# A change to a kernel

A Trainium2 kernel in raw Bass. Each change is traced through the code before it is run; then its result is given, and at the end why.

## The inputs

From the reference program:

~~~python
kernel_name = 'mk_gnn_preln_d4_gnn_r32_513a4c'
~~~

The reference program's inputs, by name, type and shape:

~~~text
x: float32 [3125, 128]
src: int32 [53125]
dst: int32 [53125]
edge_attr_128: float32 [53125, 128]
L0_gnn_Wq_w: float32 [128, 128]
L0_gnn_Wq_b: float32 [128]
L0_gnn_Wk_w: float32 [128, 128]
L0_gnn_Wk_b: float32 [128]
L0_gnn_Wv_w: float32 [128, 128]
L0_gnn_Wv_b: float32 [128]
L0_gnn_We_w: float32 [128, 128]
L0_gnn_We_b: float32 [128]
L0_gnn_a_w: float32 [1, 128]
L0_gnn_a_b: float32 [1]
L1_gnn_W: float32 [3, 128, 128]
L1_gnn_a_src: float32 [3, 128]
L1_gnn_a_dst: float32 [3, 128]
L1_gnn_b: float32 [3, 128]
L2_gnn_high_atts: float32 [1, 128]
L2_gnn_diff_atts: float32 [1, 128]
L3_gnn_W1: float32 [3, 128, 128]
L3_gnn_b1: float32 [3, 128]
L3_gnn_gamma: float32 [3, 128]
L3_gnn_beta: float32 [3, 128]
L3_gnn_bn_mean: float32 [3, 128]
L3_gnn_bn_var: float32 [3, 128]
L3_gnn_W2: float32 [3, 128, 128]
L3_gnn_b2: float32 [3, 128]
~~~

## The kernel

This version passes the check below. Parts that the changes do not touch are left out, as marked.

~~~python
import numpy as np
import concourse.bass as bass
from concourse import mybir
from contextlib import ExitStack
fp32 = mybir.dt.float32
bf16 = mybir.dt.bfloat16
fp16 = mybir.dt.float16
i32 = mybir.dt.int32
ALU = mybir.AluOpType
ACT = mybir.ActivationFunctionType
AX = mybir.AxisListType
N = 3125
E = 53125
D = 128
P = 128
# ... lines 16 to 23 left out
ET = E // EP
CT_TILES = 3
SUPER = P * CT_TILES
NSUP = -(-E // SUPER)
TAIL = E - (NSUP - 1) * SUPER
WIN = 32
# ... lines 30 to 37 left out
def build(nc, T, out, stop=99):
    ctx = ExitStack()
    with ctx:
# ... lines 41 to 48 left out
        def sb(scope, name, shape, dt):
            return scope.enter_context(nc.sbuf_tensor(name, shape, dt))
# ... lines 51 to 54 left out
        s_dram = nc.dram_tensor("s_dram", (NSUP * SUPER,), fp32, kind="Internal").ap()
# ... lines 56 to 75 left out
        def layernorm_relu(step, dve, x, h, sq, st, done, last):
            step(nc.vector.tensor_reduce(st[:, 0, :], x[:, :, :], AX.X, ALU.add))
            step(nc.vector.tensor_scalar(st[:, 1, :], st[:, 0, :], 1.0 / D, None, ALU.mult))
            for b0, b1 in HALVES:
                nc.vector.tensor_tensor(h[:, b0:b1, :], x[:, b0:b1, :], st[:, 1, b0:b1].unsqueeze(2).broadcast_to([P, b1 - b0, D]),
# ... lines 81 to 88 left out
            for b0, b1 in HALVES:
                ins = nc.vector.scalar_tensor_tensor(h[:, b0:b1, :], h[:, b0:b1, :], 0.0, st[:, 1, b0:b1].unsqueeze(2).broadcast_to([P, b1 - b0, D]),
# ... lines 91 to 93 left out
        def square_and_root(act, h, sq, st, done):
            for n, (b0, b1) in enumerate(HALVES):
                act.wait_ge(done["centred"], n + 1)
                nc.scalar.activation(sq[:, b0:b1, :], h[:, b0:b1, :], ACT.Square).then_inc(done["squared"], 1)
# ... lines 98 to 101 left out
        def tables(src_i, dst_i, win_i):
            XD = D + 1
            QKV = 3 * D + 2
            with ExitStack() as s:
# ... lines 106 to 123 left out
                full = NSUP - 1
# ... lines 125 to 130 left out
                with nc.Block() as block:
                    @block.sync
                    def _(sp):
# ... lines 134 to 137 left out
                        for b, to in (("L0_gnn_Wq_b", brow[:, 0:D]), ("L0_gnn_Wk_b", brow[:, XD:XD + D]), ("L0_gnn_Wv_b", brow[:, 2 * XD:QKV]), ("L0_gnn_We_b", bias_e[:, :])):
                            sp.dma_start(to, T[b].unsqueeze(0).broadcast_to([P, D])).then_inc(w_in, 16)
                        sp.dma_start(a_row[:, :], T["L0_gnn_a_w"].broadcast_to([P, D])).then_inc(w_in, 16)
                        sp.dma_start(a_col[:, :], T["L0_gnn_a_w"].rearrange("o d -> d o"), allow_slow_non_contiguous=True).then_inc(w_in, 16)
                        sp.dma_start(a_bias[:, :], T["L0_gnn_a_b"].unsqueeze(0).broadcast_to([P, 1])).then_inc(w_in, 16)
                        sp.wait_ge(edge_pad, 2)
                        for name, to in (("src", src_i), ("dst", dst_i)):
# ... lines 145 to 148 left out
                            sp.dma_start(to[rows:rows + 1, full, 0:left], v[m + rows * CT_TILES:E].unsqueeze(0)).then_inc(idx_in, 16)
                        sp.dma_start(win_i[0:1, :], T["dst"][0:full * SUPER + 1:SUPER].unsqueeze(0),
# ... lines 151 to 168 left out
                    def _(act):
# ... lines 170 to 173 left out
                        nc.scalar.activation(wT[:, D:2 * XD:XD], pQ[:, 1, 0:2], ACT.Copy, scale=-SLOPE).then_inc(w_sb, 1)
# ... lines 175 to 180 left out
                    def _(dve):
# ... lines 182 to 190 left out
                        step(nc.vector.tensor_tensor_reduce(out=bias_e[:, :], in0=brow[:, 0:D], in1=a_row[:, :], scale=1.0, scalar=0.0, op0=ALU.mult, op1=ALU.add,
                                                            accum_out=brow[:, D:XD]))
                        step(nc.vector.tensor_tensor_reduce(out=bias_e[:, :], in0=brow[:, XD:XD + D], in1=a_row[:, :], scale=1.0, scalar=a_bias[:, 0:1], op0=ALU.mult,
# ... lines 194 to 196 left out
                        for g in range(NG):
# ... lines 198 to 201 left out
                            nc.vector.tensor_tensor(slots[g % 2], pQ[:, :, 0:QKV], brow[:, :].unsqueeze(1).broadcast_to([P, GB, QKV]), ALU.add).then_inc(q_sb, 1)
# ... lines 203 to 222 left out
        def edges(src_i, dst_i, win_i, flag):
            NT = NSUP * CT_TILES
# ... lines 225 to 228 left out
            NQ = -(-NSUP // QUAD)
# ... lines 230 to 233 left out
            FAR = 1e30
            with ExitStack() as s:
                iota = sb(s, "e_iota", [P, NB * WIN], fp16)
                key = sb(s, "e_key", [P, NSUP, CT_TILES], fp32)
                lo = sb(s, "e_lo", [P, NSUP, CT_TILES], fp32)
                win_p = sb(s, "e_wp", [P, NQ], fp32)
                win_f = sb(s, "e_wf", [P, NQ * QUAD + 1], fp32)
# ... lines 241 to 246 stand in the diff
                linear = sb(s, "e_lin", [P, 2, CT_TILES], fp32)
                q_rows = sb(s, "e_q", [P, RING, CT_TILES, XD], fp32)
                dst_row = sb(s, "e_drow", [P, QW], i32)
                dst_oh = sb(s, "e_doh", [P, 2, CT_TILES, P], fp32)
                masked = sb(s, "e_mask", [P, CT_TILES, P], fp32)
                k_win = sb(s, "e_kwin", [P, 2, XD], fp32)
                weT = sb(s, "e_weT", [P, XD], fp32)
# ... lines 254 to 257 left out
                found = sb(s, "e_found", [P, 2, NB * WIN], bf16)
# ... lines 259 to 262 left out
                dstf = q_rows[:, :, :, :].rearrange("p a t d -> p (a t d)")[:, 0:NT].rearrange("p (s j) -> p s j", s=NSUP)
                tmp = e_in[:, 1, :, :, :].rearrange("p a t d -> p (a t d)")[:, 0:NT].rearrange("p (s j) -> p s j", s=NSUP)
                NR = NQ * QUAD
                line = q_rows[:, :, :, :].rearrange("p a t d -> p (a t d)")[0:1, :]
                row = lambda k, n=1: line[:, k * NR:(k + n) * NR]
                unit = line[:, 12 * NR:12 * NR + 2 * P - WIN]
                value = eT[:, 0, 0:4 * NQ].rearrange("p (t h) -> p t h", t=4)
                win_lo, win_hi = eT[:, 1, 0:NQ], eT[:, 1, NQ:2 * NQ]
                win_int = eT[:, 1, 2 * NQ:3 * NQ].bitcast(i32)
                hi_value = key_oh[:, :, :].rearrange("p t n -> p (t n)").bitcast(fp32)[:, 0:NQ * NB].rearrange("p (h b) -> p h b", h=NQ)
                node_oh = e_in[:, :, :, :, :].rearrange("p a b t d -> p (a b t d)")[:, 0:10 * P].rearrange("p (t h n) -> p t h n", t=2, h=5)
                pC = pb(s, "e_pC", [P, 2048])
# ... lines 275 to 281 stand in the diff
                d_ready = sem("e_d_ready")
                k_ready = [sem(f"e_k_ready{p}") for p in range(2)]
                q_first = [sem(f"e_q_first{p}") for p in range(RING)]
                q_ready = [sem(f"e_q_ready{p}") for p in range(RING)]
                step = Chain("e_dve", nc.vector)
                full = NSUP - 1
                rows = TAIL // CT_TILES
                left = TAIL - rows * CT_TILES
                e_rows = T["edge_attr_128"]
                e_view = e_rows[0:full * SUPER, :].rearrange("(s p j) d -> p s j d", p=P, j=CT_TILES)
                s_view = s_dram[0:NSUP * SUPER].rearrange("(s p j) -> p s j", p=P, j=CT_TILES)
                quad = lambda k: slice(k * WIN, (k + 1) * WIN)
                def groups_of(h):
                    return range(h * QUAD, min((h + 1) * QUAD, NSUP))
# ... lines 296 to 298 left out
                for g in range(NSUP):
# ... lines 300 to 305 left out
                assert len(place) == len(turns) == NSUP + NQ
                def bank(kind, n):
                    return pT[place[kind, n] % 2]
                def wait_bank(pe, kind, n):
                    at = place[kind, n]
                    if at >= 2:
                        what, x = turns[at - 2]
                        pe.wait_ge(S["eT_ready" if what == "T" else "least"], x + 1)
                with nc.Block() as block:
                    @block.sync
                    def _(sp):
                        sp.dma_start(weT[:, 0:D], T["L0_gnn_We_w"]).then_inc(S["w_in"], 16)
                        sp.dma_start(a_row[:, :], T["L0_gnn_a_w"].broadcast_to([P, D])).then_inc(S["w_in"], 16)
# ... lines 319 to 324 left out
                        def load_tail(i):
# ... lines 326 to 329 left out
                            sp.dma_start(e_in[rows:rows + 1, i % 2, 0, 0:left, :], e_rows[m + rows * CT_TILES:E, :].unsqueeze(0)
                                         ).then_inc(e_ready[i % 2], 16)
                        def load_quad(h):
                            if h:
                                sp.wait_ge(S["doh_ready"], h)
                            for k, g in enumerate(groups_of(h)):
                                n = min(SUPER, E - g * SUPER)
                                sp.dma_start(dst_row[quad(k), 0:n], T["dst"][g * SUPER:g * SUPER + n].unsqueeze(0).broadcast_to([WIN, n])).then_inc(d_ready, 16)
                            if h >= 2:
                                sp.wait_ge(S["mm_done"], (h - 1) * QUAD)
# ... lines 340 to 347 left out
                        for i in range(2, NSUP // 2 + 1):
                            if i < NSUP // 2:
# ... lines 350 to 354 left out
                        with sp.If(sp.value_load(flag[0:1, 0:1], min_val=0, max_val=1) > 0):
                            sp.wait_ge(S["wide"], NQ)
                            sp.dma_start(s_view, scores[:, 0:NT].rearrange("p (s j) -> p s j", j=CT_TILES)).then_inc(S["out"], 16)
                            sp.wait_ge(S["out"], 16)
                            sp.dma_start(scores[0:EP, :], s_dram[0:E].rearrange("(p j) -> p j", p=EP)).then_inc(S["back"], 16)
                            sp.wait_ge(S["back"], 16)
                    @block.gpsimd
                    def _(pool):
                        nc.gpsimd.memset(ones_row[:, :], 1.0).then_inc(S["const"], 1)
                        nc.gpsimd.iota(part[:, :], pattern=[[1, 1]], base=0, channel_multiplier=1,
                                       allow_small_or_imprecise_dtypes=True).then_inc(S["const"], 1)
                        nc.gpsimd.iota(iota[:, :], pattern=[[1, NB * WIN]], base=0, channel_multiplier=0,
# ... lines 367 to 384 left out
                        with pool.If(general > 0):
                            for g in range(NSUP):
                                if g >= RING:
                                    pool.wait_ge(S["added"], g - RING + 1)
# ... lines 389 to 391 left out
                        with pool.If(general < 1):
                            for g in range(NSUP):
                                if g >= RING:
                                    pool.wait_ge(S["added"], g - RING + 1)
                                gather(g, q_table, src_i, q_ready, ALU.bypass)
                    @block.scalar
                    def _(act):
                        act.wait_ge(S["we_tr"], 1)
                        act.wait_ge(S["w_col"], 1)
                        nc.scalar.activation(weT[:, 0:D], pT[0][:, 0:D], ACT.Copy).then_inc(S["we_sb"], 1)
                        nc.scalar.activation(weT[:, D:XD], pT[1][:, 0:1], ACT.Copy, scale=-SLOPE).then_inc(S["we_sb"], 1)
                        def turned(g):
                            act.wait_ge(S["tr_done"], g + 1)
# ... lines 405 to 410 stand in the diff
                            nc.scalar.activation(v, v, ACT.Exp, scale=-1.0, bias=nmz[:, 0, h:h + 1], accum_out=nmz[:, 1, h:h + 1]).then_inc(S["expo"], 1)
                        def copy_found(g):
                            act.wait_ge(S["oh_used"], CT_TILES * (g + 1))
                            if g >= 2:
                                act.wait_ge(S["stored"], g - 1)
                            for a, (b0, b1) in enumerate(HB):
                                o = (g % 2) * 1024 + a * 512
                                ins = nc.scalar.activation(found[:, g % 2, b0 * WIN:b1 * WIN], pC[:, o:o + (b1 - b0) * WIN], ACT.Copy)
                            ins.then_inc(S["found"], 1)
                        def relu(g):
                            act.wait_ge(S["added"], g + 1)
                            if g >= 2:
                                act.wait_ge(S["dot_done"], g - 1)
                            v = pZ[g % 2][:, 0:XW].rearrange("p (j d) -> p j d", j=CT_TILES)
# ... lines 425 to 433 stand in the diff
                            if g >= 8 and g % QUAD == 0:
                                exponentials(g // QUAD - 2)
                        exponentials(NQ - 1)
                        with act.If(act.value_load(flag[0:1, 0:1], min_val=0, max_val=1) < 1):
                            act.wait_ge(S["row_a"], 1)
                            nc.scalar.activation(row(8, 4), row(8, 4), ACT.Exp).then_inc(S["row_e"], 1)
                    @block.vector
                    def _(dve):
                        nc.vector.memset(win_f[:, NSUP:NQ * QUAD + 1], -4.0 * NP)
                        step(nc.vector.tensor_copy(win_f[0:1, 0:NSUP], win_i[0:1, :]))
                        step(nc.vector.tensor_scalar(win_f[0:1, 0:NSUP], win_f[0:1, 0:NSUP], float(NP - WIN), None, ALU.min))
                        nc.vector.tensor_copy(win_i[0:1, :], win_f[0:1, 0:NSUP]).then_inc(S["prep"], 1)
# ... lines 446 to 448 left out
                        step(nc.vector.tensor_copy(lo[:, :, :], tmp.bitcast(i32)))
                        step(nc.vector.tensor_copy(key[:, :, :], src_i[:, :, :]))
                        step(nc.vector.tensor_tensor(key[:, :, :], key[:, :, :], lo[:, :, :], ALU.subtract))
# ... lines 452 to 458 left out
                        for k in range(QUAD):
                            ins = nc.vector.tensor_tensor(is_last[quad(k), :], win_p[quad(k), :], win_f[quad(k), k + 1:NQ * QUAD + 1:QUAD], ALU.is_equal)
                        step(ins)
                        step(nc.vector.tensor_scalar(small[:, 2:3], part[:, :], 0.0, None, ALU.not_equal))
                        step(nc.vector.tensor_scalar(keep[:, :], is_last[:, :], 0.0, small[:, 2:3], ALU.is_equal, ALU.mult))
                        step(nc.vector.tensor_tensor(tmp, dstf, win_f[:, 0:NSUP].unsqueeze(2).broadcast_to([P, NSUP, CT_TILES]), ALU.subtract))
                        step(nc.vector.tensor_tensor(key[:, :, :], key[:, :, :], tmp, ALU.add))
                        good = eT[:, :, :].rearrange("p a n -> p (a n)")[:, 0:NT].rearrange("p (s j) -> p s j", s=NSUP)
# ... lines 467 to 479 left out
                        nc.vector.scalar_tensor_tensor(win_p[:, :], flag[:, 0:1].broadcast_to([P, NQ]), -2.0 * NP, win_p[:, :],
# ... lines 481 to 483 left out
                        step(nc.vector.tensor_scalar(a_row[:, :], a_row[:, :], SLOPE - 1.0, None, ALU.mult))
                        def make_dst_oh(h):
                            dve.wait_ge(d_ready, 16 * min((h + 1) * QUAD, NSUP))
                            if h >= 2:
                                dve.wait_ge(S["mm_done"], (h - 1) * QUAD)
                            if h == NQ - 1:
                                nc.vector.memset(dst_row[quad(NSUP - 1 - h * QUAD), TAIL:QW], -1).then_inc(S["tail"], 1)
# ... lines 491 to 501 stand in the diff
                                dve.wait_ge(S["oh_used"], n - KS + 1)
                            nc.vector.tensor_scalar(key_oh[:, n % KS, :], iota[:, :], key[:, g, k:k + 1], None, ALU.is_equal).then_inc(S["key_ready"], 1)
                        def store(g):
                            at = dve.value_load(win_i[0:1, g:g + 1], min_val=0, max_val=NP - WIN)
                            dve.wait_ge(S["found"], g + 1)
                            if g:
                                dve.wait_ge(S["stored"], g)
                            v = counts[:, :, bass.ds(at, WIN)]
                            nc.vector.tensor_tensor(v, v, found[:, g % 2, :].rearrange("p (b w) -> p b w", w=WIN), ALU.add).then_inc(S["stored"], 1)
                        def dots(g):
                            dve.wait_ge(S["relu"], g + 1)
                            for k in range(CT_TILES):
                                v = z[:, g % 2, k, :]
                                ins = nc.vector.tensor_tensor_reduce(out=v, in0=v, in1=a_row[:, :], scale=1.0, scalar=linear[:, g % 2, k:k + 1], op0=ALU.mult, op1=ALU.add,
                                                                     accum_out=scores[:, g * CT_TILES + k:g * CT_TILES + k + 1])
                            ins.then_inc(S["dot_done"], 1)
                        def widen(h):
                            dve.wait_ge(S["dot_done"], min((h + 1) * QUAD, NSUP))
                            if h:
                                dve.wait_ge(S["expo"], h)
                            v = scores[:, h * QUAD * CT_TILES:(h + 1) * QUAD * CT_TILES].rearrange("p (k j) -> p j k", k=QUAD)
                            nc.vector.tensor_copy(masked[:, :, :].rearrange("p j (k w) -> p j k w", k=QUAD),
                                                  v.unsqueeze(3).broadcast_to([P, CT_TILES, QUAD, WIN])).then_inc(S["wide"], 1)
                        def least(h):
                            dve.wait_ge(S["doh_ready"], h + 1)
                            dve.wait_ge(S["spread"], h + 1)
                            v = masked[:, :, :].rearrange("p j q -> p (j q)")
                            nc.vector.tensor_scalar(masked[:, :, :], dst_oh[:, h % 2, :, :], 1.0, -FAR, ALU.subtract, ALU.mult).then_inc(S["penalty"], 1)
                            dve.wait_ge(S["penalty"], h + 1)
                            nc.vector.tensor_tensor_reduce(out=v, in0=v, in1=bank("B", h)[:, 0:QW], scale=1.0, scalar=4 * FAR, op0=ALU.add, op1=ALU.min,
                                                           accum_out=nmz[:, 0, h:h + 1]).then_inc(S["least"], 1)
# ... lines 533 to 539 stand in the diff
                                store(g - 1)
                            if g < NSUP:
                                make_key(g, 2)
                            if LAG <= g:
                                dots(g - LAG)
                            if (g - LAG) % QUAD == QUAD - 1 and g > LAG:
                                widen((g - LAG) // QUAD)
                            if g >= 7 and g % QUAD == 3:
                                least(g // QUAD - 1)
# ... lines 549 to 551 left out
                        least(NQ - 1)
                        with dve.If(dve.value_load(flag[0:1, 0:1], min_val=0, max_val=1) > 0):
                            dve.wait_ge(S["back"], 16)
                            nc.vector.tensor_scalar(scores[0:EP, :], scores[0:EP, :], -1.0, None, ALU.mult)
                        with dve.If(dve.value_load(flag[0:1, 0:1], min_val=0, max_val=1) < 1):
                            end = Chain("e_end", nc.vector)
                            nm, zz = nmz[:, 0, :], nmz[:, 1, :]
                            dve.wait_ge(S["expo"], NQ)
                            end(nc.vector.scalar_tensor_tensor(zz, nm, 0.1 * FAR, zz, ALU.is_lt, ALU.mult))
                            nc.vector.tensor_tensor(value[:, 0:2, :], nmz[:, :, :], is_last[:, :].unsqueeze(1).broadcast_to([P, 2, NQ]), ALU.mult).then_inc(S["ends"], 1)
# ... lines 562 to 572 left out
                            end(nc.vector.tensor_scalar(row(1), step_row, 0.0, None, ALU.is_equal))
# ... lines 574 to 603 left out
                            end(nc.vector.tensor_scalar(row(1), row(1), 0.0, None, ALU.is_equal))
# ... lines 605 to 608 left out
                            end(nc.vector.tensor_tensor(hi_value, win_hi.unsqueeze(2).broadcast_to([P, NQ, NB]), iota[:, 0:NB].unsqueeze(1).broadcast_to([P, NQ, NB]),
                                                        ALU.is_equal))
                            nc.vector.tensor_tensor(hi_value, hi_value, value[:, 3, :].unsqueeze(2).broadcast_to([P, NQ, NB]), ALU.mult).then_inc(S["hi"], 1)
                            for n in range(NQ // 5):
                                if n >= 2:
                                    dve.wait_ge(S["node_mm"], n - 1)
                                nc.vector.tensor_tensor(node_oh[:, n % 2, :, :], iota[:, 0:P].unsqueeze(1).broadcast_to([P, 5, P]),
                                                        win_lo[:, n * 5:n * 5 + 5].unsqueeze(2).broadcast_to([P, 5, P]), ALU.is_equal).then_inc(S["node_oh"], 1)
# ... lines 617 to 619 left out
                    def _(pe):
# ... lines 621 to 624 left out
                        nc.tensor.matmul(pT[1][:, 0:1], weT[:, 0:D], a_col[:, :], start=True, stop=True).then_inc(S["w_col"], 1)
# ... lines 626 to 632 left out
                        def add_rows(g):
                            pe.wait_ge(q_ready[g % RING], (g // RING + 1) * 16 * CT_TILES)
                            nc.tensor.matmul(pZ[g % 2][:, 0:XW], ident[:, :], q_rows[:, g % RING, :, :].rearrange("p t d -> p (t d)"), start=False, stop=True,
                                             skip_group_check=True).then_inc(S["added"], 1)
                        def spread(h):
                            wait_bank(pe, "B", h)
                            pe.wait_ge(S["wide"], h + 1)
                            for j in range(CT_TILES):
                                ins = nc.tensor.matmul(bank("B", h)[:, j * P:(j + 1) * P], masked[:, j, :], ident[:, :], start=True, stop=True)
                            ins.then_inc(S["spread"], 1)
                        for kind, g in turns:
                            if kind == "B":
                                spread(g)
# ... lines 646 to 652 left out
                            pe.wait_ge(S["lo_ready"], g + 1)
                            if g >= 2:
                                pe.wait_ge(S["found"], g - 1)
                            for k in range(CT_TILES):
                                n = g * CT_TILES + k
                                pe.wait_ge(S["key_ready"], n + 1)
                                for a, (b0, b1) in enumerate(HB):
                                    o = (g % 2) * 1024 + a * 512
                                    ins = nc.tensor.matmul(pC[:, o:o + (b1 - b0) * WIN], lo_oh[:, g % 2, k, :], key_oh[:, n % KS, b0 * WIN:b1 * WIN],
                                                           start=(k == 0), stop=(k == CT_TILES - 1), skip_group_check=True)
                                ins.then_inc(S["oh_used"], 1)
                            pe.wait_ge(S["eT_ready"], g + 1)
                            pe.wait_ge(S["doh_ready"], g // QUAD + 1)
                            if g % QUAD == 0:
                                pe.wait_ge(k_ready[g // QUAD % 2], quad_loads(g // QUAD))
                            if g >= 2:
                                pe.wait_ge(S["relu"], g - 1)
# ... lines 670 to 675 left out
                            ins.then_inc(S["mm_done"], 1)
                            if g:
                                add_rows(g - 1)
                            if g == NSUP - 1:
# ... lines 680 to 701 left out
                general_counts(flag, iota, key, lo, src_i, dst_i, q_rows, e_in, dst_oh, key_oh, lo_oh, small, pC, HB)
        def general_counts(flag, iota, key, lo, src_i, dst_i, z, e_in, zeros, key_oh, lo_oh, small, pC, HB):
            NT = NSUP * CT_TILES
            hi, dstf = (z[:, k:k + 2, :, :].rearrange("p a t d -> p (a t d)")[:, 0:NT] for k in (0, 2))
            rel, good = (e_in[:, k, :, :, :].rearrange("p a t d -> p (a t d)")[:, 0:NT] for k in (0, 1))
            keys, los, srcs, dsts = (t[:, :, :].rearrange("p s j -> p (s j)") for t in (key, lo, src_i, dst_i))
            start = small[:, 2:3]
            zero = zeros[:, 0, :, :].rearrange("p j q -> p (j q)").bitcast(bf16)
            S = {n: sem(f"c_{n}") for n in ("made", "used", "zeroed", "stored", "own")}
# ... lines 711 to 713 left out
            with nc.Block() as block:
                @block.vector
                def _(dve):
                    with dve.If(dve.value_load(flag[0:1, 0:1], min_val=0, max_val=1) > 0):
# ... lines 718 to 728 left out
                        with dve.Fori(0, NP // GWIN) as w:
# ... lines 730 to 740 left out
                            with dve.Fori(0, GROUPS) as t:
                                dve.wait_ge(S["used"], w * GROUPS + t + 1)
                                for n in range(SLOTS):
                                    nc.vector.tensor_scalar(lo_oh[:, 0, n, :], iota[:, 0:P], los[:, bass.ds(t * SLOTS + n, 1)], None, ALU.is_equal)
                                    ins = nc.vector.tensor_scalar(key_oh[:, n, 0:NB * GWIN], iota[:, 0:NB * GWIN], keys[:, bass.ds(t * SLOTS + n, 1)], None, ALU.is_equal)
# ... lines 746 to 750 left out
                            ins.then_inc(S["stored"], 1)
                @block.tensor
                def _(pe):
                    with pe.If(pe.value_load(flag[0:1, 0:1], min_val=0, max_val=1) > 0):
                        pe.wait_ge(S["zeroed"], 1)
                        pe.sem_inc(S["stored"], 1)
                        with pe.Fori(0, NP // GWIN) as w:
                            pe.wait_ge(S["stored"], w + 1)
# ... lines 759 to 761 left out
                            with pe.Fori(0, GROUPS) as t:
                                pe.wait_ge(S["made"], w * GROUPS + t + 1)
                                for n in range(SLOTS):
                                    for a, (b0, b1) in enumerate(HB):
                                        ins = nc.tensor.matmul(pC[:, a * 512:a * 512 + (b1 - b0) * GWIN], lo_oh[:, 0, n, :],
                                                               key_oh[:, n, b0 * GWIN:b1 * GWIN], start=False, stop=True, skip_group_check=True)
                                ins.then_inc(S["used"], 1)
        def edge_softmax(hN, flag):
            HC = 25
            LS = 5
            with ExitStack() as s:
# ... lines 773 to 782 left out
                lo = sb(s, "s_lo", [P, ET], fp32)
                hi = sb(s, "s_hi", [P, ET], fp32)
                iota = sb(s, "s_iota", [P, P], fp16)
                iota25 = sb(s, "s_iota25", [P, NB], fp32)
                alpha = sb(s, "s_alpha", [P, 3, ET], bf16)
                lo_oh = sb(s, "s_lo_oh", [P, 2, LS, P], bf16)
# ... lines 789 to 798 left out
                hi_ready, lo_ready, hist = sem("s_hi_ready"), sem("s_lo_ready"), sem("s_hist")
# ... lines 800 to 802 left out
                with nc.Block() as block:
                    @block.sync
                    def _(sp):
                        with sp.If(sp.value_load(flag[0:1, 0:1], min_val=0, max_val=1) > 0):
                            sp.wait_ge(pad, 1)
                            sp.dma_start(dst_i[0:EP, 1:ET + 1], T["dst"].rearrange("(p j) -> p j", p=EP)).then_inc(idx_in, 16)
                            sp.dma_start(dst_i[1:EP, 0:1], T["dst"][ET - 1:E - ET:ET].unsqueeze(1), allow_slow_non_contiguous=True).then_inc(idx_in, 16)
                            sp.dma_start(dst_i[0:EP - 1, ET + 1:ET + 2], T["dst"][ET:E:ET].unsqueeze(1), allow_slow_non_contiguous=True).then_inc(idx_in, 16)
                    @block.gpsimd
                    def _(pool):
                        with pool.If(pool.value_load(flag[0:1, 0:1], min_val=0, max_val=1) > 0):
                            nc.gpsimd.iota(iota[:, :], pattern=[[1, P]], base=0, channel_multiplier=0,
                                           allow_small_or_imprecise_dtypes=True).then_inc(const, 1)
                            nc.gpsimd.iota(iota25[:, :], pattern=[[1, NB]], base=0, channel_multiplier=0,
                                           allow_small_or_imprecise_dtypes=True).then_inc(const, 1)
                            def weigh(i, par):
                                v = slice(0, EP)
                                pool.wait_ge(own, i + 1)
                                for k in range(3):
                                    ins = nc.gpsimd.tensor_tensor(hi_al[v, par, :, k, :], hi_oh[v, par, :, :],
                                                                  alpha[v, k, bass.ds(i * HC, HC)].unsqueeze(2).broadcast_to([EP, HC, NB]), ALU.mult)
# ... lines 824 to 830 left out
                    def _(dve):
                        with dve.If(dve.value_load(flag[0:1, 0:1], min_val=0, max_val=1) > 0):
# ... lines 833 to 837 left out
                            step(nc.vector.tensor_tensor(link[v, :], dstF[v, 0:ET + 1], dstF[v, 1:ET + 2], ALU.is_equal))
# ... lines 839 to 842 left out
                            for n, (back, kind) in enumerate(passes):
                                o = bwd if back else fwd
                                data = val[v, 0:ET]
                                gate = (pen if kind == "max" else link)[v, 1:ET + 1] if back else (pen if kind == "max" else link)[v, 0:ET]
                                dest = o[v, :]
                                if back:
# ... lines 849 to 852 left out
                                step(nc.vector.tensor_copy(col[v, 0:1], o[v, 0:1] if back else o[v, ET - 1:ET]))
# ... lines 854 to 864 left out
                                nc.vector.tensor_copy(rowc[0:1, 1, v], rowc[0:1, 0, 1:EP + 1] if back else rowc[0:1, 0, 0:EP]).then_inc(rc_ready, 1)
# ... lines 866 to 885 left out
                            def make_hi(i, par):
                                nc.vector.tensor_tensor(hi_oh[v, par, :, :], hi[v, bass.ds(i * HC, HC)].unsqueeze(2).broadcast_to([EP, HC, NB]),
                                                        iota25[v, :].unsqueeze(1).broadcast_to([EP, HC, NB]), ALU.is_equal).then_inc(own, 1)
                            def make_lo(i, u0):
                                for u in range(HC // LS):
                                    dve.wait_ge(hist, i * (HC // LS) + u + 1)
                                    for j in range(u * LS, (u + 1) * LS):
                                        ins = nc.vector.tensor_scalar(lo_oh[v, (u0 + u) % 2, j % LS, :], iota[v, :], lo[v, bass.ds(i * HC + j, 1)], None, ALU.is_equal)
                                    ins.then_inc(lo_ready, 1)
# ... lines 895 to 913 left out
                    def _(pe):
                        with pe.If(pe.value_load(flag[0:1, 0:1], min_val=0, max_val=1) > 0):
# ... lines 916 to 924 left out
                            def products(i, par):
                                for j in range(HC):
                                    if j == 0:
                                        pe.wait_ge(hi_ready, i + 1)
                                    if j % LS == 0:
                                        pe.wait_ge(lo_ready, i * (HC // LS) + j // LS + 1)
# ... lines 931 to 1011 left out
        def gat_layers(hbuf):
# ... lines 1013 to 1015 left out
            with ExitStack() as s:
# ... lines 1017 to 1044 left out
                def load_weights(sp, layer, w_in):
                    sp.dma_start(w_ext[:, 0:D], T["L1_gnn_W"][layer, :, :]).then_inc(w_in, 16)
                    sp.dma_start(a_col[:, 0:1], T["L1_gnn_a_src"][layer, :].unsqueeze(1)).then_inc(w_in, 16)
                    sp.dma_start(a_col[:, 1:2], T["L1_gnn_a_dst"][layer, :].unsqueeze(1)).then_inc(w_in, 16)
# ... lines 1049 to 1070 left out
                def turn_act(act, S, n):
                    act.wait_ge(S["tr"], n + 1)
                    nc.scalar.activation(hT[:, :], pL[:, 0:CHUNK], ACT.Relu).then_inc(S["tr_sb"], 1)
# ... lines 1074 to 1112 left out
        def gat(layer, last, val, nxt, rows_of, wide_of, work, hT, wT, a_col, w_ext, b_row, ones, al, al2, ap, amax, m, R, rng, flag, z, rz,
# ... lines 1114 to 1116 left out
            rows, wide = rows_of(nxt), wide_of(nxt)
# ... lines 1118 to 1132 left out
            with nc.Block() as block:
                @block.sync
                def _(sp):
                    sp.dma_start(b_row[:, :], T["L1_gnn_b"][layer, :].unsqueeze(0).broadcast_to([P, D])).then_inc(S["b_in"], 16)
# ... lines 1137 to 1139 left out
                def _(pool):
                    pool.wait_ge(S["flag"], 1)
                    with one_if(pool):
                        if not last:
                            nc.gpsimd.memset(wide[:, :, D:WD], 1.0).then_inc(S["ones"], 1)
                            pool.wait_ge(S["ones"], 1)
                @block.scalar
                def _(act):
# ... lines 1148 to 1156 left out
                    with one_if(act):
                        act.wait_ge(S["args"], 1)
                        nc.scalar.activation(rho[:, 0:NB], rho[:, 0:NB], ACT.Exp).then_inc(S["exps"], 1)
                        nc.scalar.activation(B[:, :], al[:, 0, :], ACT.Exp, scale=SLOPE).then_inc(S["exps"], 1)
                        nc.scalar.activation(C[:, :], al[:, 0, :], ACT.Exp, scale=1.0 - SLOPE).then_inc(S["exps"], 1)
                        act.wait_ge(S["exps"], 3)
                        def scale_values(b0, b1):
                            for b in range(b0, b1):
                                nc.scalar.activation(val[:, b, :], val[:, b, :], ACT.Copy, scale=B[:, b:b + 1]).then_inc(S["scaled"], 1)
                        def copy_rho(c):
                            act.wait_ge(S["spread"], c + 1)
# ... lines 1168 to 1183 left out
                def _(dve):
# ... lines 1185 to 1192 left out
                    with one_if(dve):
# ... lines 1194 to 1197 left out
                        def make_diag(c):
                            if c >= 2 and not last:
                                dve.wait_ge(S["tr"], c - 1)
                            nc.vector.tensor_tensor(diag, ident[:, :].unsqueeze(1).broadcast_to([P, GB, P]),
                                                    rho[:, c * GB:(c + 1) * GB].unsqueeze(2).broadcast_to([P, GB, P]), ALU.mult).then_inc(S["diag"], 1)
# ... lines 1203 to 1210 left out
                        def normalise(c):
# ... lines 1212 to 1222 left out
                            if not last and c + 1 < NG:
                                dve.wait_ge(S["spread"], c + 2)
# ... lines 1225 to 1228 left out
                        def relu(c):
# ... lines 1230 to 1234 left out
                        for c in range(NG):
                            for b in range(NB):
                                weights(c, b)
                                if b == 0 and c == 0:
                                    dve.wait_ge(S["spread"], 1)
# ... lines 1240 to 1250 left out
                def _(pe):
                    logit_range_pe(pe, rng, ones, S, pR)
                    pe.wait_ge(S["flag"], 1)
                    with general_if(pe):
# ... lines 1255 to 1257 left out
                        if not last:
                            pe.wait_ge(G["relu"], NG)
# ... lines 1260 to 1262 left out
                    with one_if(pe):
                        def spread(c):
# ... lines 1265 to 1270 left out
                            ins.then_inc(S["spread"], 1)
# ... lines 1272 to 1305 left out
        def own_shift_weights(tag, S, F, val, hN, work, al, al2, ap, amax, m, R, rng, z, rz, b_row, ones, ps):
# ... lines 1307 to 1312 left out
            def scalar(act):
                def exponentials(c, par):
                    for b in range(NB):
# ... lines 1316 to 1321 left out
                        nc.scalar.activation(e2[:, b % 2, :], pR[:, par, CHUNK:2 * CHUNK], ACT.Exp, bias=al2[:, b:b + 1]).then_inc(S["e_ready"], 1)
# ... lines 1323 to 1326 left out
            def vector(dve, step):
# ... lines 1328 to 1372 left out
                def relu(c):
                    v = hN[:, bass.ds((c - 1) * GB, GB), :]
                    nc.vector.tensor_scalar(v, v, 0.0, None, ALU.max).then_inc(S["relu"], 1)
# ... lines 1376 to 1394 left out
            def tensor(pe):
# ... lines 1396 to 1402 left out
                def spread(c, par):
# ... lines 1404 to 1429 left out
        def local_attention(hN):
            tag = "l2"
            WD = D + 1
            with ExitStack() as s:
# ... lines 1434 to 1456 left out
                with nc.Block() as block:
                    @block.sync
                    def _(sp):
                        sp.dma_start(w_row[:, 0, :], T["L2_gnn_high_atts"].broadcast_to([P, D])).then_inc(S["w_in"], 16)
                        sp.dma_start(w_row[:, 1, :], T["L2_gnn_diff_atts"].broadcast_to([P, D])).then_inc(S["w_in"], 16)
# ... lines 1462 to 1484 left out
        def one_shift(hN, tag, val, parts, turn, fin, al, A, rng, flag, pTurn, pO):
# ... lines 1486 to 1489 left out
            with nc.Block() as block:
# ... lines 1491 to 1512 left out
                def _(dve):
                    with dve.If(dve.value_load(flag[0:1, 0:1], min_val=0, max_val=1) < 1):
# ... lines 1515 to 1517 left out
                        for g in range(NG):
                            v = val[:, g * GB:(g + 1) * GB, :]
                            nc.vector.tensor_tensor(v, v, A[:, g * GB:(g + 1) * GB].unsqueeze(2).broadcast_to([P, GB, WD]), ALU.mult).then_inc(S["left"], 1)
# ... lines 1521 to 1573 left out
        def own_shifts(hN, tag, val, acc, e2, ones, al, ap, amax, rng, flag, pA, pB, pC, pO):
# ... lines 1575 to 1580 left out
            with nc.Block() as block:
                @block.scalar
                def _(act):
                    with act.If(act.value_load(flag[0:1, 0:1], min_val=0, max_val=1) > 0):
                        act.sem_inc(S["e_ready"], 1)
                        act.sem_inc(S["tanh"], 1)
                        with act.Fori(0, NG) as c:
                            for b in range(NB):
# ... lines 1589 to 1592 left out
                                nc.scalar.activation(e1[:, b % SLOTS, :], pA[:, 0:CHUNK], ACT.Exp, bias=al[:, b:b + 1]).then_inc(S["e_ready"], 1)
# ... lines 1594 to 1596 left out
                def _(dve):
                    with dve.If(dve.value_load(flag[0:1, 0:1], min_val=0, max_val=1) > 0):
# ... lines 1599 to 1619 left out
                        with dve.Fori(0, NG) as c:
                            nc.vector.tensor_tensor(diag, ident[:, :].unsqueeze(1).broadcast_to([P, GB, P]),
                                                    amax[:, bass.ds(c * GB, GB)].unsqueeze(2).broadcast_to([P, GB, P]), ALU.mult).then_inc(S["diag_ready"], 1)
# ... lines 1623 to 1629 left out
                            for k0, k1 in ((0, 3), (3, GB)):
                                o = pO[:, bank_of(k0, D + 1):bank_of(k0, D + 1) + (k1 - k0) * (D + 1)].rearrange("p (b w) -> p b w", w=D + 1)
                                nc.vector.tensor_scalar(z[:, k0:k1].unsqueeze(2), o[:, :, D:D + 1], TINY, None, ALU.max).then_inc(S["acc_m"], 1)
# ... lines 1633 to 1678 left out
        def gin(hN):
# ... lines 1680 to 1683 left out
            with ExitStack() as s:
# ... lines 1685 to 1705 left out
                with nc.Block() as block:
# ... lines 1707 to 1761 left out
                    def _(act):
# ... lines 1763 to 1765 left out
                        for l in range(L):
                            for c in range(NG):
# ... lines 1768 to 1771 left out
                                nc.scalar.activation(t1[:, :].rearrange("p (h n) -> p h n", h=2), halves(pM), ACT.Relu, bias=cols[:, BETA][:, l:l + 1],
                                                     scale=cols[:, GAMMA][:, l:l + 1]).then_inc(S["m1_act"], 1)
                                act.wait_ge(S["m2"], n + 1)
                                nc.scalar.activation(t1[:, :].rearrange("p (h n) -> p h n", h=2), halves(pM), ACT.Relu,
                                                     bias=cols[:, B2][:, l:l + 1]).then_inc(S["h_new"], 1)
# ... lines 1777 to 1853 left out
~~~

## The check

Each version is built for the chip and then run in the instruction-level simulator with its race detector on. The run must end, and the outputs must be finite and agree with the reference within bounds. A version can fail by a data race, a semaphore race, a deadlock, NaN or inf, wrong values, a read of memory that it has not written, or a refusal by the build. The simulator fills memory that was never written with NaN and refuses most reads of bytes that still belong to an earlier tile.

## Change 1, to the kernel above

~~~diff
--- before.py
+++ after.py
@@ -241,6 +241,7 @@
                 part = sb(s, "e_part", [P, 1], fp32)
                 key_oh = sb(s, "e_koh", [P, KS, NB * WIN], bf16)
                 lo_oh = sb(s, "e_loh", [P, 2, CT_TILES, P], bf16)
+                far = sb(s, "e_far", [P, CT_TILES, P], bf16)
                 e_in = sb(s, "e_e", [P, 2, 2, CT_TILES, D], fp32)
                 eT = sb(s, "e_eT", [P, 2, QW], fp32)
                 z = sb(s, "e_z", [P, 2, CT_TILES, D], fp32)
@@ -275,7 +276,7 @@
                 pT = [pb(s, f"e_pT{q}", [P, 512]) for q in range(2)]
                 pZ = [pb(s, f"e_pZ{q}", [P, 512]) for q in range(2)]
                 names = ("w_in", "const", "we_tr", "we_sb", "prep", "win_r", "win_b", "fl_t", "fl_r", "fl_b", "tr_done", "eT_ready", "lo_ready",
-                         "key_ready", "oh_used", "doh_ready", "found", "stored", "mm_done", "added", "relu", "dot_done", "wide", "spread", "least", "expo", "w_col", "out", "back",
+                         "far", "key_ready", "oh_used", "doh_ready", "found", "stored", "mm_done", "added", "relu", "dot_done", "wide", "spread", "least", "expo", "w_col", "out", "back",
                          "tail", "penalty", "ends", "row_a", "row_e", "row_z", "put", "node_oh", "node_mm", "hi")
                 S = {n: sem(f"e_{n}") for n in names}
                 e_ready = [sem(f"e_in_ready{p}") for p in range(2)]
@@ -405,6 +406,16 @@
                             if g >= 2:
                                 act.wait_ge(S["mm_done"], g - 1)
                             nc.scalar.activation(eT[:, g % 2, :], bank("T", g)[:, 0:QW], ACT.Copy).then_inc(S["eT_ready"], 1)
+                        def make_lo(g):
+                            if g >= 2:
+                                act.wait_ge(S["oh_used"], CT_TILES * (g - 1))
+                            if g:
+                                act.wait_ge(S["lo_ready"], g)
+                            for k in range(CT_TILES):
+                                ins = nc.scalar.activation(far[:, k, :], iota[:, 0:P], ACT.Square, scale=-1.0, bias=lo[:, g, k:k + 1])
+                            ins.then_inc(S["far"], 1)
+                            act.wait_ge(S["far"], g + 1)
+                            nc.scalar.activation(lo_oh[:, g % 2, :, :], far[:, :, :], ACT.Relu, scale=-1.0, bias=1.0).then_inc(S["lo_ready"], 1)
                         def exponentials(h):
                             act.wait_ge(S["least"], h + 1)
                             v = masked[:, :, :].rearrange("p j q -> p (j q)")
@@ -425,9 +436,13 @@
                             nc.scalar.activation(linear[:, g % 2, :].unsqueeze(2), v[:, :, D:XD], ACT.Copy)
                             nc.scalar.activation(z[:, g % 2, :, :], v[:, :, 0:D], ACT.Relu).then_inc(S["relu"], 1)
                         act.wait_ge(S["prep"], 2)
+                        make_lo(0)
                         for g in range(NSUP + LAG):
                             if g < NSUP:
                                 turned(g)
+                            if g + 1 < NSUP:
+                                make_lo(g + 1)
+                            if g < NSUP:
                                 copy_found(g)
                             if 1 <= g <= NSUP:
                                 relu(g - 1)
@@ -491,11 +506,6 @@
                                 dve.wait_ge(S["tail"], 1)
                             nc.vector.tensor_scalar(dst_oh[:, h % 2, :, :].rearrange("p j q -> p q j"), dst_row[:, :].rearrange("p (q j) -> p q j", j=CT_TILES),
                                                     win_p[:, h:h + 1], None, ALU.is_equal).then_inc(S["doh_ready"], 1)
-                        def make_lo(g):
-                            if g >= 2:
-                                dve.wait_ge(S["oh_used"], CT_TILES * (g - 1))
-                            nc.vector.tensor_tensor(lo_oh[:, g % 2, :, :], iota[:, 0:P].unsqueeze(1).broadcast_to([P, CT_TILES, P]),
-                                                    lo[:, g, :].unsqueeze(2).broadcast_to([P, CT_TILES, P]), ALU.is_equal).then_inc(S["lo_ready"], 1)
                         def make_key(g, k):
                             n = g * CT_TILES + k
                             if n >= KS:
@@ -533,7 +543,6 @@
                         make_dst_oh(0)
                         for g in range(NSUP + LAG):
                             if g < NSUP:
-                                make_lo(g)
                                 make_key(g, 0)
                                 make_key(g, 1)
                             if 1 <= g <= NSUP:
~~~

### Trace

1. Hunks in order.
 - New SBUF tile `far`, [P, 3, 128] bf16, 768 bytes per partition.
 - New semaphore `S["far"]`.
 - New `make_lo(g)` on the scalar engine: reads `iota`, `lo`, writes `far`, then `lo_oh[:, g % 2]`; waits on `oh_used`, `lo_ready`, `far`; increments `far`, `lo_ready`.
 - Scalar loop: `make_lo(0)` before the loop, `make_lo(g + 1)` between `turned(g)` and `copy_found(g)`.
 - Vector `make_lo` removed, with its `oh_used` wait and `lo_ready` increment.
 - The call in the vector loop is removed.

2. Arithmetic. Does the pair of activations still give a one-hot? The Trainium skill's ScalarE page gives `func(scale * in + bias)`. The first yields `(lo - iota)^2`; the second `relu(1 - far)`. For integers, difference 0 gives 1; difference 1 gives 0; difference 127 gives 16129, whose bf16 rounding stays far above 1, and relu gives 0. Rounding cannot bring a square of at least 1 below 1. The result is exactly 0 or 1. Any finite integer `lo` in the padded tail behaves the same. Values close correctly.

3. Shapes and operands. `far[:, k, :]` and `iota[:, 0:P]` are both [128, 128]; `lo[:, g, k:k + 1]` is a [P, 1] fp32 bias. `lo_oh[:, g % 2, :, :]` and `far[:, :, :]` are both [128, 3, 128]. All lie in SBUF, which ScalarE can read and write. The bias 1.0 is a constant; the skill allows immediate biases. Whether the builder needs a stored constant for 1.0 is not printed. `Square`, `Relu`, `Copy` and `Exp` are already used on this engine.

4. Same-engine hazard on `far`. Can the `Relu` read stale squares? Three squares go out in order and the last carries the increment. For g=0, `far` becomes 1 and the wait is for 1. For g=1 it becomes 2, wait 2. For g=138 it is 139, wait 139. The queue is FIFO, and the completion wait covers the read-after-write. Can the next squares overwrite `far` while the relu still reads? `act.wait_ge(S["lo_ready"], g)`: g=1 waits for 1, given by `make_lo(0)`; g=138 waits for 138. The relu of g-1 has finished. Both directions are ordered. Each threshold counts increments of one engine only, since the vector increment is gone.

5. Reuse of `lo_oh`. Can g=2 overwrite slot 0 while PE reads it? The wait is `oh_used >= 3 * (2 - 1) = 3`; `oh_used` rises once per k, so 3 means all of group 0 is used. For g=3 it is 6, group 1. For g=138 it is 411 = 3 * 137, groups 0 through 136, and slot 0 was last read by group 136. PE waits `lo_ready >= g + 1`: group 0 needs 1, group 138 needs 139. Calls are `make_lo(0)` plus g+1 for g=0..137, totalling 139. The counts meet exactly.

6. First reads of `iota` and `lo` on the new engine. `iota` is written by the pool, third of the printed `const` increments; `lo` is written by `step(nc.vector.tensor_copy(lo[:, :, :], tmp.bitcast(i32)))`. The scalar engine's guard is `act.wait_ge(S["prep"], 2)`. The first `prep` increment precedes the `lo` write; the second is in a left-out line. It should protect the vector scratch `good`, which is a view of `eT`, against `turned(0)`, and `good` is formed after `lo` and `key` are computed. That puts `lo` before it. For `iota`, the vector engine must have waited on `const` for `part`; whether that wait includes `iota`, and precedes the second increment, is not printed. Nothing printed shows a violation; this is the riskiest read.

7. Deadlock around the start. PE group 0 needs `lo_ready` 1. The scalar engine produces it after `prep` 2 and `we_sb`, neither depending on the histogram. At g=0, `turned(0)` needs `tr_done` 1, then `make_lo(1)` needs `lo_ready` 1. `copy_found(0)` needs `oh_used` 3, which PE gives with `lo_ready` 1 and three keys. No circle.

8. Deadlock in a middle trip. Scalar trip g=8: `turned(8)`, then `make_lo(9)` waits `oh_used >= 24`, already met by `copy_found(7)` in trip 7. `relu(7)` needs `added` 8, from `add_rows(7)` in PE group 8, whose `lo_oh` came in trip 7. Then `exponentials(0)` waits for `least(0)`, made by vector trip 7. That vector trip needs `found` 7 from scalar trip 6, and `spread(0)`. Group 10 is the first whose `lo_oh` lies behind `exponentials(0)`, while vector trip 8, feeding group 8 keys, already lies behind `least(0)`. The new gate is later than the existing one, so no cycle is formed.

9. Last trips. At g=137 `make_lo(138)` runs; at g=138 the guard stops it. PE group 138 waits for 139, available. Trips 139 onward only run relu and exponentials.

10. Removed vector wait. Did another vector write lean on `oh_used >= 3(g-1)`? `make_key` carries `oh_used >= n - KS + 1`; `make_dst_oh` carries `mm_done`; `store` carries `found` and `stored`. Each still has its own guard. `general_counts` uses `lo_oh` in a later block, after this block's scalar work.

11. Space. 768 bytes is small, but the kernel reuses scratch heavily. `counts` spans 25 by NP elements, its dtype is left out, and `RING`, `KS` and the outer allocations are too. The total cannot be formed; a refusal remains open.

12. Weighing. No printed line gives a fault. The riskiest access is the scalar read of `iota` and `lo`, held by `prep >= 2`; next is the unprinted space margin. The buffer reuse, counts and values all close, so the forecast is a pass, with a race or build refusal as residual risks.

Verdict before the run: it passes the check (chance of passing: 70 in 100).

### Result

The version passed the check. It also gave the right result on a Trainium2 chip.

## Why change 1 passed

A near version deadlocked:

~~~text
DeadlockException: Deadlock detected!
simulate(): machine quiescent with 21 timeline(s) still parked — deadlock:
  The program has branches, so an instruction said to be still to come may never run.
  Core 0: DVE is stuck at I-13485 (EventSemaphore, just before kernel.py:519): e_found (Sem117) is 138 and must be >= 139. Everything found on this core that adds to it has run; ACT I-9413 (Activation, kernel.py:429) is the last in program order.
  Core 0: ACT is stuck at I-9430 (Activation, kernel.py:422): e_least (Sem125) is 33 and must be >= 34. DVE I-36869 (ISA, kernel.py:540) would add 1, but comes 12 instructions after I-13485, where DVE is stuck; 1 more instruction would add to it.
[cut]
~~~

From that version to this one:

~~~diff
--- before.py
+++ after.py
@@ -443,4 +443,5 @@
                             if g + 1 < NSUP:
                                 make_lo(g + 1)
+                            if g < NSUP:
                                 copy_found(g)
                             if 1 <= g <= NSUP:
~~~

The easiest place to break is the split of the scalar loop's guards. `make_lo` now runs one group ahead, so its call needs `if g + 1 < NSUP`, while `copy_found(g)` needs its own `if g < NSUP`. E is 53125 and SUPER is 384, so NSUP is 139.

In this version `copy_found` runs for g = 0 to 138 and `found` reaches 139. `store(138)`, called in vector trip 139, waits for `g + 1` = 139 and proceeds. `make_lo` runs for 0 to 138: once before the loop and 138 times inside it.

The near version lacks the second guard, so `copy_found(g)` sits under `g + 1 < NSUP`. It runs only for 0 to 137. The message shows this: `e_found` "is 138 and must be >= 139", with every increment already run. `least(33)` comes after `store(138)` in that same vector trip. The scalar engine, likely at `exponentials(33)` in trip 140, waits for `e_least` 34 and has 33. The rule comes from the code: a wait's threshold must not exceed the increments that its producer's guards allow.

Buffer reuse also holds. `oh_used` at 3(g-1) frees the `lo_oh` slot. `lo_ready` at g shows the previous read of `far` is complete, and `far` at g + 1 orders the squares before the `Relu`.

The trace in hindsight. The forecast was right. Steps 4 and 5 carried it, closing `far` and the `lo_oh` slots with correct thresholds. Step 9 handled the last `make_lo` but did not count `copy_found` at g = 138, and step 1 omitted the restored `if g < NSUP`; that is the line whose absence deadlocks. Step 6 rested on left-out lines for the second `prep` increment and the wait on `iota`. Step 11 left the space total open. The pass settles that the build accepts the space and operands, and that the check reported no race or unwritten read here; the right result on the chip agrees with the values in step 2.

To carry over. When a producer call is moved one iteration ahead inside a guarded loop, recheck the guard of every neighbouring call in that block, and count its increments on the last trip against the largest threshold waited for.
